# A change to a kernel

A Trainium2 kernel in Tile for eight cores. Each change is traced through the code before it is run; then its result is given, and at the end why.

## The inputs

From the reference program:

~~~python
kernel_name = 'mk_prb_d1_jaxref_r8_367c42'
_drawn_inputs = setup_float32
def setup_float32(seed: int=0):
    np.random.seed(seed)
    _w = jnp.asarray
    def _L0_attn_setup():
        import jax, jax.numpy as jnp
        import numpy as np
        EMBED_DIM = 128
        NUM_HEADS = 16
        D_K = EMBED_DIM // NUM_HEADS
        B, T = (4, 256)
        key = jax.random.key(0)
        k_x, k_wqkv, k_wo = jax.random.split(key, 3)
        x = jax.random.normal(k_x, (B, T, EMBED_DIM), dtype=jnp.float32)
        std = np.sqrt(2.0 / EMBED_DIM).astype(np.float32)
        W_qkv = jax.random.normal(k_wqkv, (EMBED_DIM, 3 * EMBED_DIM), dtype=jnp.float32) * std
        b_qkv = jnp.zeros((3 * EMBED_DIM,), dtype=jnp.float32)
        W_o = jax.random.normal(k_wo, (EMBED_DIM, EMBED_DIM), dtype=jnp.float32) * std
        b_o = jnp.zeros((EMBED_DIM,), dtype=jnp.float32)
        return {'x': x, 'W_qkv': W_qkv, 'b_qkv': b_qkv, 'W_o': W_o, 'b_o': b_o}
    _L0_attn_in = _L0_attn_setup()
    def _L0_ffn_setup():
        import jax, jax.numpy as jnp
        import numpy as np
        B, S, D, F, E, K = (2, 256, 128, 256, 8, 2)
        key = jax.random.key(0)
        ks = jax.random.split(key, 5)
        scale = 0.02
        return {'x': jax.random.normal(ks[0], (B, S, D), dtype=jnp.float32), 'Wg': jax.random.normal(ks[1], (E, D), dtype=jnp.float32) * scale, 'W1': jax.random.normal(ks[2], (E, F, D), dtype=jnp.float32) * scale, 'W2': jax.random.normal(ks[3], (E, F, D), dtype=jnp.float32) * scale, 'W3': jax.random.normal(ks[4], (E, D, F), dtype=jnp.float32) * scale}
    _L0_ffn_in = _L0_ffn_setup()
    _d = {'L0_attn_x': _L0_attn_in['x'], 'L0_attn_W_qkv': _L0_attn_in['W_qkv'], 'L0_attn_b_qkv': _L0_attn_in['b_qkv'], 'L0_attn_W_o': _L0_attn_in['W_o'], 'L0_attn_b_o': _L0_attn_in['b_o'], 'L0_ffn_Wg': _L0_ffn_in['Wg'], 'L0_ffn_W1': _L0_ffn_in['W1'], 'L0_ffn_W2': _L0_ffn_in['W2'], 'L0_ffn_W3': _L0_ffn_in['W3']}
    _x0 = _d['L0_attn_x']
    _d['L0_attn_x'] = jax.random.normal(jax.random.fold_in(jax.random.key(0), 1), (4, 512, 128), dtype=_x0.dtype)
    del _x0
    return _d
def setup_float32(seed=0):
    import zlib
    import numpy as np
    out = dict(_drawn_inputs(seed))
    spreads = {'L0_attn_b_qkv': (0.0, 0.1), 'L0_attn_b_o': (0.0, 0.345)}
    factors = {'L0_ffn_Wg': 8.0, 'L0_ffn_W1': 8.0, 'L0_ffn_W2': 8.0, 'L0_ffn_W3': 8.0}
    for name, (base, spread) in spreads.items():
        noise = np.random.default_rng([zlib.crc32(name.encode()), seed]).standard_normal(out[name].shape)
        drawn = base * np.exp(spread * noise) if base else spread * noise
        out[name] = jnp.asarray(drawn.astype(out[name].dtype))
    for name, factor in factors.items():
        out[name] = (out[name] * factor).astype(out[name].dtype)
    return out
def setup_inputs():
    return {k: jnp.asarray(v).astype(jnp.bfloat16) for k, v in setup_float32(0).items()}
~~~

## The kernel

This version passes the check below.

~~~python
import ml_dtypes
import numpy as np
import concourse.bass as bass
from concourse import mybir
from concourse.kernels.custom_comms.operand import get_peer_info
from concourse.libnrt import ArmIdentity, TRN2_NUM_CORES_PER_NODE
BF = mybir.dt.bfloat16
F32 = mybir.dt.float32
I32 = mybir.dt.int32
ACT = mybir.ActivationFunctionType
ALU = mybir.AluOpType
AX = mybir.AxisListType
ENG = mybir.EngineType
T, D, H, DK, E, F = 512, 128, 16, 8, 8, 256
NEG = -1.0e30
SCALE = float(DK) ** -0.5
SUM_LO, SUM_HI = 1.0e-18, 1.0e18
N_ARMS = 4 * TRN2_NUM_CORES_PER_NODE
def input_shard_spec():
    every = ("core_a", "core_b", "hbm")
    return {
        "L0_attn_x": (("core_a", "core_b"), None, None),
        "L0_ffn_W1": (every, None, None),
        "L0_ffn_W2": (every, None, None),
        "L0_ffn_W3": (every, None, None),
    }
def _chip(arm):
    first = int(arm) // 8 * 8
    cores = [ArmIdentity(k, n=N_ARMS) for k in range(first, first + 8)]
    return [c.pa for c in sorted(cores, key=lambda c: c.logical % 8)]
def _engines(src, dst):
    return get_peer_info(src, dst).peer_dma_mask.bit_count()
def _constants():
    ident = np.eye(128, dtype=np.float32)
    iota = np.tile(np.arange(8, dtype=np.float32), (128, 1))
    hmx = np.zeros((128, 8, 64), np.float32)
    hmx[np.arange(128), (np.arange(128) // DK) % 8, :] = 1.0
    c = np.arange(2)[:, None, None, None]
    k = np.arange(64)[None, :, None, None]
    p = np.arange(2)[None, None, :, None]
    i = np.arange(64)[None, None, None, :]
    keep = (2 * k + c <= 2 * i + p).astype(np.float32).reshape(128, 128)
    q = np.arange(128)[:, None, None, None, None]
    p = np.arange(2)[None, :, None, None, None]
    f = np.arange(2)[None, None, :, None, None]
    c = np.arange(2)[None, None, None, :, None]
    k = np.arange(64)[None, None, None, None, :]
    tri = np.where(128 * f + 2 * k + c > 2 * q + p, NEG, 0.0).astype(np.float32).reshape(128, 2, 256)
    cb = np.concatenate([ident, keep, iota], axis=1)
    return cb, hmx, tri
def kernel(tc, ins, outs):
    nc = tc.nc
    x = ins["L0_attn_x"]
    wqkv, bqkv = ins["L0_attn_W_qkv"], ins["L0_attn_b_qkv"]
    wo, bo = ins["L0_attn_W_o"], ins["L0_attn_b_o"]
    wg, w1, w2, w3 = ins["L0_ffn_Wg"], ins["L0_ffn_W1"], ins["L0_ffn_W2"], ins["L0_ffn_W3"]
    out = outs[0]
    cb_np, hmx_np, tri_np = _constants()
    cb_d = nc.inline_tensor(cb_np.astype(ml_dtypes.bfloat16), name="const_cb")
    hmx_d = nc.inline_tensor(hmx_np.astype(ml_dtypes.bfloat16), name="const_hm")
    tri_d = nc.inline_tensor(tri_np.astype(ml_dtypes.bfloat16), name="const_tri")
    with (
        tc.sbuf_pool(name="sb", bufs=1) as sb,
        tc.psum_pool(name="ps", bufs=2) as ps,
        tc.psum_pool(name="ms", bufs=3) as ms,
        tc.psum_pool(name="ps1", bufs=1) as ps1,
        nc.allow_low_precision(reason="bf16 operands"),
    ):
        order = tc.manual_schedule(engines={ENG.PE, ENG.DVE, ENG.Activation, ENG.Pool})
        order.__enter__()
        x_sb = sb.tile([128, 2, 2, D], BF, name="x_sb")
        nc.sync.dma_start(out=x_sb[:], in_=x[0].rearrange("(a q c) d -> q a c d", a=2, c=2))
        cbt = sb.tile([128, 264], BF, name="cbt")
        nc.sync.dma_start(out=cbt[:], in_=cb_d[:, :])
        ident, iota = cbt[:, 0:128], cbt[:, 256:264]
        keep2 = cbt[:, 128:256].rearrange("k (p i) -> k p i", p=2)
        wqkv_sb = sb.tile([128, 384], BF, name="wqkv_sb")
        nc.scalar.dma_start(out=wqkv_sb[:], in_=wqkv[:, :])
        bqv = sb.tile([128, 2], BF, name="bqv")
        nc.gpsimd.dma_start(out=bqv[:], in_=bqkv.rearrange("(s p) -> p s", s=3)[:, 0::2])
        hmx = sb.tile([128, 8, 64], BF, name="hmx")
        wg_sb = sb.tile([8, D], BF, name="wg_sb")
        nc.gpsimd.dma_start(out=wg_sb[:], in_=wg[:, :])
        wn = sb.tile([128, 3, 2, D], BF, name="wn")
        bo_sb = sb.tile([1, D], BF, name="bo_sb")
        wo_sb = sb.tile([128, D], BF, name="wo_sb")
        tri = sb.tile([128, 2, 256], BF, name="tri")
        nc.sync.dma_start(out=wn[:, 0], in_=w1[0].rearrange("(p s) d -> p s d", s=2))
        nc.sync.dma_start(out=wn[:, 1], in_=w2[0].rearrange("(p s) d -> p s d", s=2))
        nc.sync.dma_start(out=wn[:, 2].rearrange("d s f -> d (s f)"), in_=w3[0])
        nc.sync.dma_start(out=hmx[:], in_=hmx_d[:, :, :])
        nc.sync.dma_start(out=wo_sb[:], in_=wo[:, :])
        nc.sync.dma_start(out=bo_sb[:], in_=bo[:].rearrange("(o d) -> o d", o=1))
        nc.sync.dma_start(out=tri[:], in_=tri_d[:, :, :])
        nc.scalar.preload_act_table_set("natural_log_exp_and_others")
        zero = sb.tile([128, 512], BF, name="zero")
        nc.vector.memset(zero[:], 0.0)
        eps = sb.tile([128, 1], F32, name="eps")
        nc.vector.memset(eps[:], 1e-5)
        ones = sb.tile([128, 128], BF, name="ones")
        nc.vector.memset(ones[:], 1.0)
        pid = nc.vector.partition_id()
        par = nc.vector.snap(pid % 2, min_val=0, max_val=1)
        P = sb.tile([128, 4, H, 4, 64], BF, name="P")
        vaug = sb.tile([128, 4, H, DK + 1], BF, name="vaug")
        recv = sb.tile([128, 4, 2, 2, D], BF, name="recv")
        bq = sb.tile([128, 1], F32, name="bq")
        bv = sb.tile([128, 128], BF, name="bv")
        nc.gpsimd.memset(vaug[:, :, :, DK : DK + 1], 1.0)
        nc.gpsimd.memset(P[:, 1, :, 0, :], 0.0)
        nc.gpsimd.tensor_copy(bq[:], bqv[:, 0:1])
        nc.gpsimd.memset(P[:, 3, :, 2, :], 0.0)
        nc.gpsimd.tensor_copy(bv[:], bqv[:, 1:2].to_broadcast([128, 128]))
        bank = ps1.tile([128, 512], F32, name="bank")
        av = bank[:, 0:288].rearrange("p (a h d) -> p a h d", a=2, h=H)
        av0 = nc.tensor.matmul(
            bank[:], lhsT=zero[:, 0:128], rhs=zero[:], start=True, stop=False, skip_group_check=True,
        )
        def after(ins, first):
            tc.add_manual_dep(
                ins.ins, first.ins.name,
                mybir.DependencyInfo(mybir.DependencyClass.NoSync, mybir.DependencyReason.DATA),
                reason="psum group order",
            )
        def accumulate(dst, first, lhsT, rhs):
            m = nc.tensor.matmul(dst, lhsT=lhsT, rhs=rhs, start=False, stop=False, skip_group_check=True)
            after(m, first)
        def spin(n):
            for _ in range(n):
                accumulate(bank[:, 288:512], av0, zero[:, 0:128], zero[:, 0:224])
        spin(12)
        st = sb.tile([128, 4, 6], F32, name="st")
        mv = sb.tile([128, 2, 2, 2], F32, name="mv")
        lnv = sb.tile([128, 2, 2], F32, name="lnv")
        rstd = sb.tile([128, 2, 2], F32, name="rstd")
        xn = sb.tile([128, 2, 2, D], BF, name="xn")
        for a in range(2):
            for c in range(2):
                nc.vector.bn_stats(st[:, 2 * a + c, :], x_sb[:, a, c, :])
            for c in range(2):
                nc.vector.bn_aggr(mv[:, a, c, :], st[:, 2 * a + c, :])
            nc.scalar.activation(lnv[:, a, :], mv[:, a, :, 1], ACT.Ln, bias=eps[:])
            nc.scalar.activation(rstd[:, a, :], lnv[:, a, :], ACT.Exp, scale=-0.5)
        def apply_norm(a, c):
            nc.vector.tensor_scalar(
                xn[:, a, c, :], x_sb[:, a, c, :], mv[:, a, c, 0:1], rstd[:, a, c : c + 1],
                op0=ALU.subtract, op1=ALU.mult,
            )
        xT = sb.tile([128, 4, 128], BF, name="xT")
        xoT = sb.tile([128, 2, 128], BF, name="xoT")
        tps = [ms.tile([128, 2, 128], BF, name=f"tp{a}", tag="ms") for a in range(2)]
        qps = [ms.tile([128, 128], F32, name="q0", tag="ms"), None]
        kps = [ms.tile([128, 256], F32, name=f"k{a}", tag="ms") for a in range(2)]
        vps = ms.tile([128, 4, H, DK], F32, name="vps", tag="ms")
        qps[1] = ms.tile([128, 128], F32, name="q1", tag="ms")
        wps = ps.tile([128, 6, 128], BF, name="wps", tag="sc")
        rps = ps.tile([128, 5, 128], BF, name="rps", tag="sc")
        def flip_x(a):
            for c in range(2):
                nc.tensor.transpose(tps[a][:, c, :], xn[:, a, c, :], ident)
        def keep_x(a, copy):
            copy(
                xT[:, 2 * a : 2 * a + 2, :].rearrange("p f (c i) -> p f c i", c=2),
                tps[a][:].rearrange("p c (f i) -> p f c i", f=2),
            )
        def own_x(a):
            nc.vector.tensor_copy(
                xoT[:, a, :].rearrange("p (f i) -> p f i", f=2), xT[:, 2 * a : 2 * a + 2, bass.ds(par * 64, 64)]
            )
        KT = sb.tile([128, 512], BF, name="KT")
        qT = sb.tile([128, 256], BF, name="qT")
        QE = sb.tile([128, 8, 4, 64], BF, name="QE")
        def mm_k(a):
            nc.tensor.matmul(
                kps[a][:], lhsT=wqkv_sb[:, 128:256], rhs=xT[:, 2 * a : 2 * a + 2, :],
                start=True, stop=True,
            )
        def mm_q(a):
            nc.tensor.matmul(
                qps[a][:], lhsT=wqkv_sb[:, 0:128], rhs=xoT[:, a, :], start=True, stop=True
            )
        def keep_k(a):
            nc.scalar.copy(KT[:, 256 * a : 256 * a + 256], kps[a][:])
        def keep_q(a):
            nc.vector.tensor_scalar(
                qT[:, 128 * a : 128 * a + 128], qps[a][:], bq[:], None, op0=ALU.add
            )
        def expand_q(t):
            nc.vector.tensor_tensor(
                QE[:, :, t, :], qT[:, 64 * t : 64 * t + 64].unsqueeze(1).to_broadcast([128, 8, 64]), hmx[:],
                op=ALU.mult,
            )
        xo = sb.tile([128, 2, D], BF, name="xo")
        keep = sb.tile([128, 64], BF, name="keep")
        own = sb.tile([128, 2, 2], F32, name="own")
        def scores(j, t):
            s = ps.tile([128, 2, 8, 64], F32, name="s", tag="sc")
            for g in range(2):
                rows = slice(64 * g, 64 * g + 64)
                nc.tensor.matmul(
                    s[:, g, :, :], lhsT=KT[rows, 128 * j : 128 * j + 128], rhs=QE[rows, :, t, :], start=True, stop=True
                )
            nc.scalar.activation(P[:, j, :, t, :], s[:].rearrange("p g h i -> p (g h) i"), ACT.Exp, scale=SCALE)
            if j == t:
                eng = nc.gpsimd if j in (0, 2) else nc.vector
                eng.tensor_tensor(
                    P[:, j, :, t, :], P[:, j, :, t, :], keep[:].unsqueeze(1).to_broadcast([128, H, 64]), op=ALU.mult
                )
        def attend(a, j):
            for h in range(H):
                accumulate(
                    av[:, a, h, :], av0, P[:, j, h, 2 * a : 2 * a + 2, :].rearrange("p t i -> p (t i)"),
                    vaug[:, j, h, :],
                )
        rs = sb.tile([128, 2, H], F32, name="rs")
        at = sb.tile([128, 2, H, DK], BF, name="at")
        good = sb.tile([128, 2, H], BF, name="good")
        def normalize(a):
            nc.vector.reciprocal(rs[:, a, :], av[:, a, :, DK])
            nc.vector.tensor_tensor(
                at[:, a], av[:, a, :, 0:DK], rs[:, a, :].unsqueeze(2).to_broadcast([128, H, DK]), op=ALU.mult
            )
        atT = sb.tile([128, 2, 128], BF, name="atT")
        xr = sb.tile([128, 2, D], F32, name="xr")
        def project():
            atp = ms.tile([128, 2, 128], BF, name="atp", tag="ms")
            for a in range(2):
                nc.tensor.transpose(atp[:, a, :], at[:, a, :, :].rearrange("p h d -> p (h d)"), ident)
            nc.vector.tensor_copy(atT[:], atp[:])
            yo = ms.tile([128, 2, D], F32, name="yo", tag="ms")
            for a in range(2):
                nc.tensor.matmul(yo[:, a, :], lhsT=ones[0:1, :], rhs=bo_sb[:], start=True, stop=False)
                nc.tensor.matmul(yo[:, a, :], lhsT=bv[:], rhs=wo_sb[:], start=False, stop=False)
                nc.tensor.matmul(yo[:, a, :], lhsT=atT[:, a, :], rhs=wo_sb[:], start=False, stop=True)
            nc.vector.tensor_tensor(xr[:], yo[:], xo[:], op=ALU.add)
        rT = sb.tile([128, 5, 128], BF, name="rT")
        wgT = rT[:, 4, 0:8]
        gate = sb.tile([128, 2, 8], BF, name="gate")
        gsb = sb.tile([128, 3, 8], F32, name="gsb")
        sc = sb.tile([128, 2, 8], F32, name="sc")
        m8 = sb.tile([128, 2, 8], F32, name="m8")
        i8 = sb.tile([128, 2, 8], mybir.dt.uint32, name="i8")
        i8f = sb.tile([128, 2, 2], F32, name="i8f")
        dm = sb.tile([128, 2], F32, name="dm")
        e2 = sb.tile([128, 2], F32, name="e2")
        pr = sb.tile([128, 2, 2], F32, name="pr")
        pick = sb.tile([128, 2, 2, 8], F32, name="pick")
        def gating_scores():
            gps = ms.tile([128, 3, 2, 8], F32, name="gps", tag="ms")
            for a in range(2):
                for c in range(2):
                    nc.tensor.matmul(gps[:, a, c, :], lhsT=rT[:, 2 * a + c, :], rhs=wgT, start=True, stop=True)
            nc.tensor.matmul(gps[:, 2, 0, :], lhsT=ones[:], rhs=wgT, start=True, stop=True)
            return gps
        def gating_steps(gps):
            nc.vector.tensor_copy(gsb[:, 0:2, :].unsqueeze(2), gps[:, 0:2, bass.ds(par, 1), :])
            nc.vector.tensor_copy(gsb[:, 2, :], gps[:, 2, 0, :])
            yield
            nc.vector.tensor_tensor(
                sc[:], gsb[:, 2, :].unsqueeze(1).to_broadcast([128, 2, 8]),
                own[:, :, 0].unsqueeze(2).to_broadcast([128, 2, 8]), op=ALU.mult,
            )
            yield
            nc.vector.tensor_tensor(sc[:], gsb[:, 0:2, :], sc[:], op=ALU.subtract)
            yield
            for a in range(2):
                nc.vector.max(m8[:, a, :], sc[:, a, :])
            yield
            nc.vector.tensor_tensor(dm[:], m8[:, :, 1], m8[:, :, 0], op=ALU.subtract)
            for a in range(2):
                nc.vector.max_index(i8[:, a, :], m8[:, a, :], sc[:, a, :])
            yield
            nc.vector.tensor_tensor(dm[:], dm[:], own[:, :, 1], op=ALU.mult)
            nc.vector.tensor_copy(i8f[:], i8[:, :, 0:2])
            yield
        def gating_exp():
            nc.scalar.activation(e2[:], dm[:], ACT.Exp)
        def weight_steps():
            nc.vector.tensor_scalar(pr[:, :, 0], e2[:], 1.0, None, op0=ALU.add)
            nc.vector.tensor_tensor(
                pick[:], iota.unsqueeze(1).unsqueeze(1).to_broadcast([128, 2, 2, 8]),
                i8f[:].unsqueeze(3).to_broadcast([128, 2, 2, 8]), op=ALU.is_equal,
            )
            yield
            nc.vector.reciprocal(pr[:, :, 0], pr[:, :, 0])
            yield
            nc.vector.tensor_tensor(pr[:, :, 1], pr[:, :, 0], e2[:], op=ALU.mult)
            yield
            nc.vector.tensor_tensor(pick[:], pick[:], pr[:].unsqueeze(3).to_broadcast([128, 2, 2, 8]), op=ALU.mult)
            yield
            nc.vector.tensor_tensor(gate[:], pick[:, :, 0, :], pick[:, :, 1, :], op=ALU.add)
        xe = sb.tile([128, E, 2, 128], BF, name="xe")
        def gate_x(half):
            gb = ms.tile([128, 4, 2, 128], BF, name="gb", tag="ms")
            for n in range(4):
                for a in range(2):
                    e = 4 * half + n
                    nc.tensor.transpose(gb[:, n, a, :], gate[:, a, e : e + 1].to_broadcast([128, 128]), ident)
            nc.vector.tensor_tensor(
                xe[:, 4 * half : 4 * half + 4, :, :], gb[:], xoT[:].unsqueeze(1).to_broadcast([128, 4, 2, 128]),
                op=ALU.mult,
            )
        wt = sb.tile([128, 6, 128], BF, name="wt")
        wall = sb.tile([128, E, 6, 128], BF, name="wall")
        for a in range(2):
            for c in range(2):
                nc.tensor.transpose(rps[:, 2 * a + c, :], x_sb[:, a, c, :], ident)
        nc.tensor.transpose(rps[:, 4, 0:8], wg_sb[:], ident[0:8, 0:8])
        for m in range(3):
            for s in range(2):
                blk = wn[:, m].rearrange("d s f -> d (s f)")[:, s::2] if m == 2 else wn[:, m, s, :]
                nc.tensor.transpose(wps[:, 2 * m + s, :], blk, ident)
        apply_norm(0, 0)
        apply_norm(0, 1)
        flip_x(0)
        apply_norm(1, 0)
        apply_norm(1, 1)
        nc.scalar.copy(wt[:], wps[:])
        keep_x(0, nc.vector.tensor_copy)
        own_x(0)
        spin(2)
        flip_x(1)
        mm_k(0)
        mm_q(0)
        keep_k(0)
        keep_x(1, nc.vector.tensor_copy)
        nc.scalar.copy(rT[:, 0:2, :], rps[:, 0:2, :])
        mm_k(1)
        keep_k(1)
        keep_q(0)
        expand_q(0)
        nc.scalar.copy(rT[:, 2:4, :], rps[:, 2:4, :])
        nc.vector.tensor_copy(rT[:, 4, 0:8], rps[:, 4, 0:8])
        nc.vector.tensor_copy(keep[:].unsqueeze(1), keep2[:, bass.ds(par, 1), :])
        with tc.collective(replica_groups=[list(range(8))], shared_outs=[wall[:]], sems=1) as cc:
            (landed,) = cc.sems
            for arm in tc.SwitchCoreId([ENG.Pool], n=N_ARMS):
                rank = arm.logical % 8
                cores = _chip(arm)
                for k in range(8):
                    dst = (rank + k) % 8
                    peer = get_peer_info(arm.pa, cores[dst])
                    cc.remote_dma(
                        wall[:, rank], wt[:], remote_sem=landed, pid=peer.peer_pid,
                        routing_id=peer.peer_routing_id, dma_engine_mask=peer.peer_dma_mask,
                    )
                cc.wait_inc(landed, sum(_engines(c, arm.pa) for c in cores), acquire=[wall[:]])
        nc.gpsimd.memset(recv[:], 0.0)
        def mm_v(j):
            nc.tensor.matmul(vps[:, j, :, :], lhsT=xT[:, j, :], rhs=wqkv_sb[:, 256:384], start=True, stop=True)
        for j in range(4):
            mm_v(j)
        spin(2)
        scores(0, 0)
        expand_q(1)
        scores(1, 1)
        own_x(1)
        mm_q(1)
        gps = gating_scores()
        keep_q(1)
        expand_q(2)
        expand_q(3)
        scores(0, 1)
        nc.vector.tensor_copy(own[:, :, 0].unsqueeze(2), mv[:, :, bass.ds(par, 1), 0])
        nc.vector.tensor_copy(own[:, :, 1].unsqueeze(2), rstd[:, :, bass.ds(par, 1)])
        nc.vector.tensor_copy(vaug[:, :, :, 0:DK], vps[:])
        steps = gating_steps(gps)
        next(steps)
        nc.vector.tensor_copy(xo[:].unsqueeze(2), x_sb[:, :, bass.ds(par, 1), :])
        for _ in steps:
            pass
        scores(2, 2)
        attend(0, 1)
        gating_exp()
        scores(3, 3)
        attend(0, 0)
        for _ in weight_steps():
            pass
        scores(0, 2)
        gate_x(0)
        attend(1, 3)
        scores(0, 3)
        gate_x(1)
        normalize(0)
        scores(1, 2)
        attend(1, 0)
        scores(1, 3)
        def first(a, quad):
            h1 = ps.tile([128, 4, 2, 128], F32, name="h1", tag="sc")
            for n in range(4):
                for s in range(2):
                    nc.tensor.matmul(
                        h1[:, n, s, :], lhsT=wall[:, 4 * quad + n, s, :], rhs=xoT[:, a, :], start=True, stop=True
                    )
            return h1
        def silu(h1, lo, hi):
            sl = sb.tile([128, hi - lo, 2, 128], BF, name="sl", bufs=6)
            nc.scalar.activation(sl[:], h1[:, lo:hi], ACT.Silu)
            return sl
        def second(a, pair):
            h2 = ms.tile([128, 2, 2, 128], F32, name="h2", tag="ms")
            for n in range(2):
                for s in range(2):
                    e = 2 * pair + n
                    nc.tensor.matmul(
                        h2[:, n, s, :], lhsT=wall[:, e, 2 + s, :], rhs=xe[:, e, a, :], start=True, stop=True
                    )
            return h2
        def hidden(sl, h2):
            hid = sb.tile([128, 2, 2, 128], BF, name="hid", bufs=8)
            nc.vector.tensor_tensor(hid[:], sl, h2[:], op=ALU.mult)
            return hid
        def third(a, pair, hid):
            for n in range(2):
                for s in range(2):
                    accumulate(acc[:, a, :], acc0, hid[:, n, s, :], wall[:, 2 * pair + n, 4 + s, :])
        acc = ms.tile([128, 2, D], F32, name="acc", tag="ms")
        acc0 = nc.tensor.matmul(
            acc[:].rearrange("p a d -> p (a d)"), lhsT=zero[:, 0:128], rhs=zero[:, 0:256],
            start=True, stop=False, skip_group_check=True,
        )
        kept = {}
        def keep_second(a, pair):
            h2 = second(a, pair)
            kept[a, pair] = sb.tile([128, 2, 2, 128], BF, name=f"h2_{a}{pair}")
            nc.vector.tensor_copy(kept[a, pair][:], h2[:])
        keep_second(0, 0)
        scores(2, 3)
        attend(1, 1)
        nc.scalar.preload_act_table_set("silu_and_others")
        keep_second(0, 1)
        h00 = first(0, 0)
        attend(1, 2)
        normalize(1)
        nc.vector.tensor_scalar(good[:], av[:, :, :, DK], SUM_LO, None, op0=ALU.is_ge)
        nc.vector.scalar_tensor_tensor(good[:], av[:, :, :, DK], SUM_HI, good[:], op0=ALU.is_le, op1=ALU.mult)
        cnt = sb.tile([1, 1], I32, name="cnt")
        cntf = sb.tile([1, 1], F32, name="cntf")
        keep_second(0, 2)
        h01 = first(0, 1)
        cps = ms.tile([1, 32], F32, name="cps", tag="ms")
        nc.tensor.matmul(cps[:], lhsT=ones[:, 0:1], rhs=good[:].rearrange("p a h -> p (a h)"), start=True, stop=True)
        sl = {}
        sl[0, 0] = silu(h00, 0, 4)
        nc.vector.tensor_reduce(cntf[:], cps[:], axis=AX.X, op=ALU.add)
        keep_second(0, 3)
        nc.vector.tensor_copy(cnt[:], cntf[:])
        hid = {}
        hid[0, 0] = hidden(sl[0, 0][:, 0:2], kept[0, 0])
        hid[0, 1] = hidden(sl[0, 0][:, 2:4], kept[0, 1])
        h10 = first(1, 0)
        sl[0, 1] = silu(h01, 0, 4)
        third(0, 0, hid[0, 0])
        third(0, 1, hid[0, 1])
        project()
        h2 = {}
        h2[1, 0] = second(1, 0)
        hid[0, 2] = hidden(sl[0, 1][:, 0:2], kept[0, 2])
        hid[0, 3] = hidden(sl[0, 1][:, 2:4], kept[0, 3])
        h11 = first(1, 1)
        sl[1, 0] = silu(h10, 0, 4)
        third(0, 2, hid[0, 2])
        third(0, 3, hid[0, 3])
        h2[1, 1] = second(1, 1)
        hid[1, 0] = hidden(sl[1, 0][:, 0:2], h2[1, 0])
        hid[1, 1] = hidden(sl[1, 0][:, 2:4], h2[1, 1])
        h2[1, 2] = second(1, 2)
        third(1, 0, hid[1, 0])
        h2[1, 3] = second(1, 3)
        third(1, 1, hid[1, 1])
        sla = silu(h11, 0, 2)
        slb = silu(h11, 2, 4)
        hid[1, 2] = hidden(sla[:], h2[1, 2])
        third(1, 2, hid[1, 2])
        hid[1, 3] = hidden(slb[:], h2[1, 3])
        third(1, 3, hid[1, 3])
        order.__exit__(None, None, None)
        count = nc.values_load(
            cnt[0:1, 0:1], min_val=0, max_val=4096,
        )
        with tc.If(count < 2 * H * 128):
            with tc.For_i(0, 8, 1) as hh:
                qs = sb.tile([128, 256], BF, name="qs")
                nc.vector.tensor_copy(
                    qs[:].unsqueeze(1), QE[:, bass.ds(hh, 1), :, :].rearrange("p h t i -> p h (t i)")
                )
                for g in range(2):
                    rows = slice(64 * g, 64 * g + 64)
                    for a in range(2):
                        n = 2 * a + 2
                        sf = ps.tile([128, 2, 256], F32, name="sf", tag="sc")
                        nc.tensor.matmul(
                            sf[:, 0 : a + 1].rearrange("q a k -> q (a k)"),
                            lhsT=qs[rows, 128 * a : 128 * a + 128],
                            rhs=KT[rows, 0 : 256 * (a + 1)], start=True, stop=True,
                        )
                        sm = sb.tile([128, 2, 256], F32, name="sm", tag="sm")
                        if a:
                            nc.vector.tensor_copy(sm[:, 0, :], sf[:, 0, :])
                        nc.vector.tensor_tensor(
                            sm[:, a, :].unsqueeze(1), sf[:, a, :].unsqueeze(1),
                            tri[:, bass.ds(par, 1), :], op=ALU.add,
                        )
                        mx = sb.tile([128, 1], F32, name="mx", tag="mx")
                        nc.vector.tensor_reduce(
                            mx[:], sm[:, 0 : a + 1, :].rearrange("q a k -> q (a k)"), axis=AX.X, op=ALU.max
                        )
                        nc.vector.tensor_scalar(mx[:], mx[:], -SCALE, None, op0=ALU.mult)
                        pf = sb.tile([128, 512], BF, name="pf", tag="pf")
                        nc.scalar.activation(
                            pf[:, 0 : 256 * (a + 1)],
                            sm[:, 0 : a + 1, :].rearrange("q a k -> q (a k)"), ACT.Exp, scale=SCALE, bias=mx[:],
                        )
                        pt = ps.tile([128, 4, 128], BF, name="pt", tag="sc")
                        for j in range(n):
                            nc.tensor.transpose(pt[:, j, :], pf[:, 128 * j : 128 * j + 128], ident)
                        pts = sb.tile([128, 4, 128], BF, name="pts", tag="pts")
                        nc.vector.tensor_copy(pts[:, 0:n, :], pt[:, 0:n, :])
                        avf = ps.tile([128, DK + 1], F32, name="avf", tag="sc")
                        for j in range(n):
                            nc.tensor.matmul(
                                avf[:], lhsT=pts[:, j, :],
                                rhs=vaug[:, j, bass.ds(hh + 8 * g, 1), :].rearrange("p h d -> p (h d)"),
                                start=j == 0, stop=j == n - 1,
                            )
                        rf = sb.tile([128, 1], F32, name="rf", tag="rf")
                        nc.vector.reciprocal(rf[:], avf[:, DK : DK + 1])
                        nc.vector.tensor_scalar(
                            at[:, a, bass.ds(hh + 8 * g, 1), :].rearrange("p h d -> p (h d)"), avf[:, 0:DK], rf[:],
                            None, op0=ALU.mult,
                        )
            project()
        o = sb.tile([128, 2, D], BF, name="o")
        nc.vector.tensor_tensor(o[:], acc[:], xr[:], op=ALU.add)
        with tc.collective(
            replica_groups=[list(range(8))], shared_outs=[recv[:]], sems=1
        ) as cc:
            (arrived,) = cc.sems
            for arm in tc.SwitchCoreId([ENG.Pool], n=N_ARMS):
                rank = arm.logical % 8
                cores = _chip(arm)
                if rank:
                    peer = get_peer_info(arm.pa, cores[0])
                    for a in range(2):
                        cc.remote_dma(
                            recv[:, rank // 2, a, rank % 2, :], o[:, a, :], remote_sem=arrived,
                            pid=peer.peer_pid, routing_id=peer.peer_routing_id,
                            dma_engine_mask=peer.peer_dma_mask,
                        )
                else:
                    cc.wait_entry_barrier(synchronizes=[recv[:]])
                    cc.wait_inc(arrived, 2 * sum(_engines(c, arm.pa) for c in cores[1:]), acquire=[recv[:]])
        ov = out.rearrange("b (a q p) d -> q b a p d", a=2, p=2)
        nc.sync.dma_start(out=ov[:, 0, :, 0, :], in_=o[:])
        nc.scalar.dma_start(out=ov[:, 0, :, 1, :], in_=recv[:, 0, :, 1, :])
        nc.sync.dma_start(
            out=ov[:, 1:4].rearrange("q b a p d -> q (b a) (p d)"),
            in_=recv[:, 1:4].rearrange("q b a p d -> q (b a) (p d)"),
        )
~~~

## The check

Each version is built for the chip and then run in the instruction-level simulator with its race detector on. The run must end, and the outputs must be finite and agree with the reference within bounds. A version can fail by a data race, a semaphore race, a deadlock, NaN or inf, wrong values, a read of memory that it has not written, or a refusal by the build. The simulator fills memory that was never written with NaN and refuses most reads of bytes that still belong to an earlier tile. Tile gives a tile its slot at its first write; tiles of one tag take their slots in the order in which the code first writes them, while other ready work may be reordered; a deadlock over slots is found when the kernel is built.

## Change 1, to the kernel above

~~~diff
--- before.py
+++ after.py
@@ -106,11 +106,13 @@
         recv = sb.tile([128, 4, 2, 2, D], BF, name="recv")
         bq = sb.tile([128, 1], F32, name="bq")
         bv = sb.tile([128, 128], BF, name="bv")
+        KT = [sb.tile([128, 512], BF, name=f"KT{g}") for g in range(2)]
         nc.gpsimd.memset(vaug[:, :, :, DK : DK + 1], 1.0)
+        for g in range(2):
+            nc.gpsimd.memset(KT[g][64 - 64 * g : 128 - 64 * g, :], 0.0)
         nc.gpsimd.memset(P[:, 1, :, 0, :], 0.0)
         nc.gpsimd.tensor_copy(bq[:], bqv[:, 0:1])
-        nc.gpsimd.memset(P[:, 3, :, 2, :], 0.0)
-        nc.gpsimd.tensor_copy(bv[:], bqv[:, 1:2].to_broadcast([128, 128]))
+        nc.gpsimd.memset(recv[:], 0.0)
         bank = ps1.tile([128, 512], F32, name="bank")
         av = bank[:, 0:288].rearrange("p (a h d) -> p a h d", a=2, h=H)
         av0 = nc.tensor.matmul(
@@ -154,7 +156,7 @@
         vps = ms.tile([128, 4, H, DK], F32, name="vps", tag="ms")
         qps[1] = ms.tile([128, 128], F32, name="q1", tag="ms")
         wps = ps.tile([128, 6, 128], BF, name="wps", tag="sc")
-        rps = ps.tile([128, 5, 128], BF, name="rps", tag="sc")
+        rps = ps.tile([128, 520], BF, name="rps", tag="sc")
         def flip_x(a):
             for c in range(2):
                 nc.tensor.transpose(tps[a][:, c, :], xn[:, a, c, :], ident)
@@ -167,7 +169,6 @@
             nc.vector.tensor_copy(
                 xoT[:, a, :].rearrange("p (f i) -> p f i", f=2), xT[:, 2 * a : 2 * a + 2, bass.ds(par * 64, 64)]
             )
-        KT = sb.tile([128, 512], BF, name="KT")
         qT = sb.tile([128, 256], BF, name="qT")
         QE = sb.tile([128, 8, 4, 64], BF, name="QE")
         def mm_k(a):
@@ -180,7 +181,9 @@
                 qps[a][:], lhsT=wqkv_sb[:, 0:128], rhs=xoT[:, a, :], start=True, stop=True
             )
         def keep_k(a):
-            nc.scalar.copy(KT[:, 256 * a : 256 * a + 256], kps[a][:])
+            for g in range(2):
+                rows = slice(64 * g, 64 * g + 64)
+                nc.scalar.copy(KT[g][rows, 256 * a : 256 * a + 256], kps[a][rows, :])
         def keep_q(a):
             nc.vector.tensor_scalar(
                 qT[:, 128 * a : 128 * a + 128], qps[a][:], bq[:], None, op0=ALU.add
@@ -196,16 +199,14 @@
         def scores(j, t):
             s = ps.tile([128, 2, 8, 64], F32, name="s", tag="sc")
             for g in range(2):
-                rows = slice(64 * g, 64 * g + 64)
                 nc.tensor.matmul(
-                    s[:, g, :, :], lhsT=KT[rows, 128 * j : 128 * j + 128], rhs=QE[rows, :, t, :], start=True, stop=True
+                    s[:, g, :, :], lhsT=KT[g][:, 128 * j : 128 * j + 128], rhs=QE[:, :, t, :], start=True, stop=True
                 )
             nc.scalar.activation(P[:, j, :, t, :], s[:].rearrange("p g h i -> p (g h) i"), ACT.Exp, scale=SCALE)
-            if j == t:
-                eng = nc.gpsimd if j in (0, 2) else nc.vector
-                eng.tensor_tensor(
-                    P[:, j, :, t, :], P[:, j, :, t, :], keep[:].unsqueeze(1).to_broadcast([128, H, 64]), op=ALU.mult
-                )
+        def mask(j):
+            nc.vector.tensor_tensor(
+                P[:, j, :, j, :], P[:, j, :, j, :], keep[:].unsqueeze(1).to_broadcast([128, H, 64]), op=ALU.mult
+            )
         def attend(a, j):
             for h in range(H):
                 accumulate(
@@ -222,19 +223,20 @@
             )
         atT = sb.tile([128, 2, 128], BF, name="atT")
         xr = sb.tile([128, 2, D], F32, name="xr")
-        def project():
+        def turn():
             atp = ms.tile([128, 2, 128], BF, name="atp", tag="ms")
             for a in range(2):
                 nc.tensor.transpose(atp[:, a, :], at[:, a, :, :].rearrange("p h d -> p (h d)"), ident)
             nc.vector.tensor_copy(atT[:], atp[:])
+        def project():
             yo = ms.tile([128, 2, D], F32, name="yo", tag="ms")
             for a in range(2):
                 nc.tensor.matmul(yo[:, a, :], lhsT=ones[0:1, :], rhs=bo_sb[:], start=True, stop=False)
                 nc.tensor.matmul(yo[:, a, :], lhsT=bv[:], rhs=wo_sb[:], start=False, stop=False)
                 nc.tensor.matmul(yo[:, a, :], lhsT=atT[:, a, :], rhs=wo_sb[:], start=False, stop=True)
             nc.vector.tensor_tensor(xr[:], yo[:], xo[:], op=ALU.add)
-        rT = sb.tile([128, 5, 128], BF, name="rT")
-        wgT = rT[:, 4, 0:8]
+        rT = sb.tile([128, 520], BF, name="rT")
+        wgT = rT[:, 512:520]
         gate = sb.tile([128, 2, 8], BF, name="gate")
         gsb = sb.tile([128, 3, 8], F32, name="gsb")
         sc = sb.tile([128, 2, 8], F32, name="sc")
@@ -249,7 +251,7 @@
             gps = ms.tile([128, 3, 2, 8], F32, name="gps", tag="ms")
             for a in range(2):
                 for c in range(2):
-                    nc.tensor.matmul(gps[:, a, c, :], lhsT=rT[:, 2 * a + c, :], rhs=wgT, start=True, stop=True)
+                    nc.tensor.matmul(gps[:, a, c, :], lhsT=rT[:, 256 * a + 128 * c : 256 * a + 128 * c + 128], rhs=wgT, start=True, stop=True)
             nc.tensor.matmul(gps[:, 2, 0, :], lhsT=ones[:], rhs=wgT, start=True, stop=True)
             return gps
         def gating_steps(gps):
@@ -302,36 +304,38 @@
             )
         wt = sb.tile([128, 6, 128], BF, name="wt")
         wall = sb.tile([128, E, 6, 128], BF, name="wall")
-        for a in range(2):
-            for c in range(2):
-                nc.tensor.transpose(rps[:, 2 * a + c, :], x_sb[:, a, c, :], ident)
-        nc.tensor.transpose(rps[:, 4, 0:8], wg_sb[:], ident[0:8, 0:8])
-        for m in range(3):
+        def flip_w(m):
             for s in range(2):
                 blk = wn[:, m].rearrange("d s f -> d (s f)")[:, s::2] if m == 2 else wn[:, m, s, :]
                 nc.tensor.transpose(wps[:, 2 * m + s, :], blk, ident)
+        for a in range(2):
+            for c in range(2):
+                nc.tensor.transpose(rps[:, 256 * a + 128 * c : 256 * a + 128 * c + 128], x_sb[:, a, c, :], ident)
+        nc.tensor.transpose(rps[:, 512:520], wg_sb[:], ident[0:8, 0:8])
+        flip_w(0)
+        flip_w(1)
         apply_norm(0, 0)
         apply_norm(0, 1)
         flip_x(0)
         apply_norm(1, 0)
         apply_norm(1, 1)
-        nc.scalar.copy(wt[:], wps[:])
+        nc.scalar.copy(wt[:, 0:4], wps[:, 0:4])
+        flip_w(2)
         keep_x(0, nc.vector.tensor_copy)
+        flip_x(1)
+        nc.scalar.copy(wt[:, 4:6], wps[:, 4:6])
+        nc.vector.tensor_copy(keep[:].unsqueeze(1), keep2[:, bass.ds(par, 1), :])
         own_x(0)
-        spin(2)
-        flip_x(1)
         mm_k(0)
         mm_q(0)
         keep_k(0)
         keep_x(1, nc.vector.tensor_copy)
-        nc.scalar.copy(rT[:, 0:2, :], rps[:, 0:2, :])
+        spin(2)
         mm_k(1)
         keep_k(1)
         keep_q(0)
+        nc.vector.tensor_copy(own[:, :, 0].unsqueeze(2), mv[:, :, bass.ds(par, 1), 0])
         expand_q(0)
-        nc.scalar.copy(rT[:, 2:4, :], rps[:, 2:4, :])
-        nc.vector.tensor_copy(rT[:, 4, 0:8], rps[:, 4, 0:8])
-        nc.vector.tensor_copy(keep[:].unsqueeze(1), keep2[:, bass.ds(par, 1), :])
         with tc.collective(replica_groups=[list(range(8))], shared_outs=[wall[:]], sems=1) as cc:
             (landed,) = cc.sems
             for arm in tc.SwitchCoreId([ENG.Pool], n=N_ARMS):
@@ -345,45 +349,56 @@
                         routing_id=peer.peer_routing_id, dma_engine_mask=peer.peer_dma_mask,
                     )
                 cc.wait_inc(landed, sum(_engines(c, arm.pa) for c in cores), acquire=[wall[:]])
-        nc.gpsimd.memset(recv[:], 0.0)
+        nc.gpsimd.memset(P[:, 3, :, 2, :], 0.0)
+        nc.gpsimd.tensor_copy(bv[:], bqv[:, 1:2].to_broadcast([128, 128]))
         def mm_v(j):
             nc.tensor.matmul(vps[:, j, :, :], lhsT=xT[:, j, :], rhs=wqkv_sb[:, 256:384], start=True, stop=True)
         for j in range(4):
             mm_v(j)
-        spin(2)
+        spin(1)
         scores(0, 0)
         expand_q(1)
-        scores(1, 1)
         own_x(1)
         mm_q(1)
+        scores(1, 1)
+        nc.vector.tensor_copy(rT[:], rps[:])
         gps = gating_scores()
         keep_q(1)
+        nc.vector.tensor_copy(own[:, :, 1].unsqueeze(2), rstd[:, :, bass.ds(par, 1)])
         expand_q(2)
+        scores(0, 1)
         expand_q(3)
-        scores(0, 1)
-        nc.vector.tensor_copy(own[:, :, 0].unsqueeze(2), mv[:, :, bass.ds(par, 1), 0])
-        nc.vector.tensor_copy(own[:, :, 1].unsqueeze(2), rstd[:, :, bass.ds(par, 1)])
+        steps = gating_steps(gps)
+        next(steps)
         nc.vector.tensor_copy(vaug[:, :, :, 0:DK], vps[:])
-        steps = gating_steps(gps)
-        next(steps)
+        next(steps)
+        scores(2, 2)
         nc.vector.tensor_copy(xo[:].unsqueeze(2), x_sb[:, :, bass.ds(par, 1), :])
+        next(steps)
+        mask(0)
+        next(steps)
+        scores(3, 3)
+        attend(0, 0)
+        mask(1)
+        next(steps)
+        next(steps)
+        gating_exp()
+        attend(0, 1)
+        scores(0, 2)
+        mask(2)
+        steps = weight_steps()
+        next(steps)
+        mask(3)
+        next(steps)
+        scores(0, 3)
+        normalize(0)
         for _ in steps:
             pass
-        scores(2, 2)
-        attend(0, 1)
-        gating_exp()
-        scores(3, 3)
-        attend(0, 0)
-        for _ in weight_steps():
-            pass
-        scores(0, 2)
+        attend(1, 3)
         gate_x(0)
-        attend(1, 3)
-        scores(0, 3)
-        gate_x(1)
-        normalize(0)
         scores(1, 2)
         attend(1, 0)
+        gate_x(1)
         scores(1, 3)
         def first(a, quad):
             h1 = ps.tile([128, 4, 2, 128], F32, name="h1", tag="sc")
@@ -414,59 +429,59 @@
             for n in range(2):
                 for s in range(2):
                     accumulate(acc[:, a, :], acc0, hid[:, n, s, :], wall[:, 2 * pair + n, 4 + s, :])
-        acc = ms.tile([128, 2, D], F32, name="acc", tag="ms")
-        acc0 = nc.tensor.matmul(
-            acc[:].rearrange("p a d -> p (a d)"), lhsT=zero[:, 0:128], rhs=zero[:, 0:256],
-            start=True, stop=False, skip_group_check=True,
-        )
         kept = {}
         def keep_second(a, pair):
             h2 = second(a, pair)
             kept[a, pair] = sb.tile([128, 2, 2, 128], BF, name=f"h2_{a}{pair}")
             nc.vector.tensor_copy(kept[a, pair][:], h2[:])
         keep_second(0, 0)
+        keep_second(0, 1)
         scores(2, 3)
+        nc.scalar.preload_act_table_set("silu_and_others")
         attend(1, 1)
-        nc.scalar.preload_act_table_set("silu_and_others")
-        keep_second(0, 1)
+        keep_second(0, 2)
         h00 = first(0, 0)
         attend(1, 2)
+        keep_second(0, 3)
+        h01 = first(0, 1)
         normalize(1)
         nc.vector.tensor_scalar(good[:], av[:, :, :, DK], SUM_LO, None, op0=ALU.is_ge)
         nc.vector.scalar_tensor_tensor(good[:], av[:, :, :, DK], SUM_HI, good[:], op0=ALU.is_le, op1=ALU.mult)
         cnt = sb.tile([1, 1], I32, name="cnt")
         cntf = sb.tile([1, 1], F32, name="cntf")
-        keep_second(0, 2)
-        h01 = first(0, 1)
+        sl, hid = {}, {}
+        sl[0, 0] = silu(h00, 0, 4)
+        keep_second(1, 0)
+        turn()
         cps = ms.tile([1, 32], F32, name="cps", tag="ms")
         nc.tensor.matmul(cps[:], lhsT=ones[:, 0:1], rhs=good[:].rearrange("p a h -> p (a h)"), start=True, stop=True)
-        sl = {}
-        sl[0, 0] = silu(h00, 0, 4)
         nc.vector.tensor_reduce(cntf[:], cps[:], axis=AX.X, op=ALU.add)
-        keep_second(0, 3)
-        nc.vector.tensor_copy(cnt[:], cntf[:])
-        hid = {}
         hid[0, 0] = hidden(sl[0, 0][:, 0:2], kept[0, 0])
         hid[0, 1] = hidden(sl[0, 0][:, 2:4], kept[0, 1])
+        nc.vector.tensor_copy(cnt[:], cntf[:])
         h10 = first(1, 0)
         sl[0, 1] = silu(h01, 0, 4)
+        project()
+        acc = ms.tile([128, 2, D], F32, name="acc", tag="ms")
+        acc0 = nc.tensor.matmul(
+            acc[:].rearrange("p a d -> p (a d)"), lhsT=zero[:, 0:128], rhs=zero[:, 0:256],
+            start=True, stop=False, skip_group_check=True,
+        )
+        h2 = {}
+        h2[1, 1] = second(1, 1)
+        h2[1, 2] = second(1, 2)
         third(0, 0, hid[0, 0])
         third(0, 1, hid[0, 1])
-        project()
-        h2 = {}
-        h2[1, 0] = second(1, 0)
         hid[0, 2] = hidden(sl[0, 1][:, 0:2], kept[0, 2])
         hid[0, 3] = hidden(sl[0, 1][:, 2:4], kept[0, 3])
         h11 = first(1, 1)
         sl[1, 0] = silu(h10, 0, 4)
         third(0, 2, hid[0, 2])
         third(0, 3, hid[0, 3])
-        h2[1, 1] = second(1, 1)
-        hid[1, 0] = hidden(sl[1, 0][:, 0:2], h2[1, 0])
+        hid[1, 0] = hidden(sl[1, 0][:, 0:2], kept[1, 0])
         hid[1, 1] = hidden(sl[1, 0][:, 2:4], h2[1, 1])
-        h2[1, 2] = second(1, 2)
+        h2[1, 3] = second(1, 3)
         third(1, 0, hid[1, 0])
-        h2[1, 3] = second(1, 3)
         third(1, 1, hid[1, 1])
         sla = silu(h11, 0, 2)
         slb = silu(h11, 2, 4)
@@ -492,7 +507,7 @@
                         nc.tensor.matmul(
                             sf[:, 0 : a + 1].rearrange("q a k -> q (a k)"),
                             lhsT=qs[rows, 128 * a : 128 * a + 128],
-                            rhs=KT[rows, 0 : 256 * (a + 1)], start=True, stop=True,
+                            rhs=KT[g][rows, 0 : 256 * (a + 1)], start=True, stop=True,
                         )
                         sm = sb.tile([128, 2, 256], F32, name="sm", tag="sm")
                         if a:
@@ -529,6 +544,7 @@
                             at[:, a, bass.ds(hh + 8 * g, 1), :].rearrange("p h d -> p (h d)"), avf[:, 0:DK], rf[:],
                             None, op0=ALU.mult,
                         )
+            turn()
             project()
         o = sb.tile([128, 2, D], BF, name="o")
         nc.vector.tensor_tensor(o[:], acc[:], xr[:], op=ALU.add)
~~~

### Trace

Step 1. The hunks in order.
- `KT` becomes two tiles, `KT0` and `KT1`. The Pool clears half of each, `memset(recv)` moves before the first collective, and the `P[:,3,:,2,:]` memset and the `bv` copy leave this place.
- `rps` becomes [128, 520], tag `sc`.
- `keep_k` makes two ACT copies per `a`.
- `scores` contracts over 128 rows, and the masks move to `mask(j)` on DVE.
- `project` is split into `turn` (tile `atp`) and `project` (tile `yo`).
- `rT` and `wgT` become flat.
- The weight transposes become `flip_w(m)`, and `wt` is copied in two parts. `keep` and `own[:,:,0]` are filled earlier.
- After the collective come the Pool memset of `P[:,3,:,2,:]` and the `bv` copy.
- The gating, weight, score and attend order is new, with one `rT` copy.
- `acc` is first written after `yo`, and `kept[1,0]` replaces `h2[1,0]`.
- The fallback uses `KT[g][rows]` and calls `turn()` and `project()`.

Step 2. Are all bytes of `KT` written, and is the arithmetic the same? The memset `KT[g][64 - 64 * g : 128 - 64 * g, :]` covers rows 64..127 for g=0 and rows 0..63 for g=1. `keep_k` fills rows `64 * g : 64 * g + 64`, columns 0..255 and then 256..511. Every row is written before `scores(0,0)`. With g=0, rows 64..127 multiply finite `QE` by 0.0, so the sum equals the old 64-row one. The fallback's `KT[g][rows]` meets `qs[rows]` on the same partitions. Names differ by `g`; `kept` already holds several untagged tiles of different names live in one bufs=1 pool, so KT0 and KT1 do not share a slot.

Step 3. Operand rules. The ACT reads PSUM rows 64..127 into the same SBUF rows. The Pool memsets touch SBUF only. `rps` takes 1040 bytes, one bank; the last transpose fills 512:520 and the four others fill 0:512, so the whole-tile copy `rT[:] <- rps[:]` reads only written bytes. Runs are even and begin on 4-byte boundaries, which is where the Trainium skill's PSUM page says a 2-byte transpose lands each element at its own address. `rT[:, 256a+128c : +128]` equals the old block `2a+c`.

Step 4. `wps` is read in part while a part is still to be written. `copy(wt[:, 0:4], wps[:, 0:4])` follows `flip_w(0)` and `flip_w(1)`; `flip_w(2)` writes 4:6 of the same bank after it, then the ACT copies 4:6. Does PE writing against ACT reading collide? Both are accesses of one tile, and Tile serializes two engines on one bank. The PE waits for the ACT, whose earlier Ln and Exp need only DVE statistics, so no cycle arises. The collective sends `wt` after both copies.

Step 5. Slots of `sc` (two). First writes: `rps`, `wps`, then s00, s11, s01 and so on. `rps` now lives until the DVE `rT` copy, which the text places after `scores(1,1)`. Can PE wait for ever? s00 may take the slot of `wps`, and s11 that of s00 once its Exp has run. Should s00 instead wait for `rps`, the DVE work before the `rT` copy is `expand_q(0)`, `expand_q(1)` and `own_x(1)`, which need q0 and `xT`, both produced by PE before s00. Either choice makes progress.

Step 6. Slots of `ms` (three). Early: tp0, tp1, k0; q0 needs tp0 freed by `keep_x(0)`, k1 needs tp1 freed by `keep_x(1)`, vps needs k0, q1 needs q0, gps needs k1. All those readers precede on DVE or ACT. Late: gb, gb, h2(0,0) to h2(0,3), h2(1,0), atp, cps, yo, acc, h2(1,1), h2(1,2), h2(1,3).
- cps waits for the h2(0,3) copy, yo for the h2(1,0) copy, acc for the `atT` copy.
- h2(1,1) waits for the `cntf` reduce, h2(1,2) for the `xr` add. The DVE reaches `xr` after hid(0,0) and hid(0,1), which need `silu(h00)`; PE has issued h00 well before.
- h2(1,3) waits for hid(1,1), which needs `silu(h10)`; h10 was issued earlier on PE.
`acc` stays until `o`; the fallback's atp and yo have the two other slots. This closes without a cycle.

Step 7. The generators. `gating_steps` yields six times. The calls are one after creation, one after `vaug`, one after `xo`, one after `mask(0)`, two after `mask(1)`: six. The sixth performs `dm * own[:,:,1]` and the `i8f` copy, and `gating_exp` follows. `own[:,:,0]` is written before the second call and `own[:,:,1]` before the sixth. `weight_steps` yields four times: two calls, then `for _ in steps` runs pr1, pick and finally `gate`. Both `gate_x` calls come later. No statement is left unrun.

Step 8. Does any `attend` read `P` before its mask? `mask(0)` precedes `attend(0,0)`, which also needs `scores(0,1)`: present. `mask(1)` precedes `attend(0,1)`. `mask(3)` precedes `attend(1,3)`, and `mask(2)` precedes `attend(1,2)`. All ten scores and all six attends are there. `vaug` is copied before the first attend. `keep` is filled before any mask.

Step 9. `P[:,3,:,2,:]` is cleared by the Pool after the collective wait. `attend(1,3)` reads it later in the text, so a dependency orders it. PE then waits on the arrival of all cores' weights; the sends read only `wt`, which precedes every attend, so there is likely no cross-core cycle. `bv` is first read in `project`.

Step 10. `memset(recv)` earlier: can it meet a remote write? Remote writes into `recv` belong to the second collective, with `wait_entry_barrier(synchronizes=[recv[:]])` on rank 0. The memset moves earlier still and stays ahead of that collective, whose `shared_outs` names `recv`.

Step 11. Bank `bank`. `normalize(0)` reads after `attend(0,1)`, then `attend(1,3)` writes the same bank; Tile's same-bank order holds them apart. The DVE reaches `normalize(0)` after `mask(2)`, the first weight step (needing `e2`, ACT after the exponent of s33) and `mask(3)`. PE needs none of the later DVE results to issue s33 or `attend(0,1)`; s03 needs only a slot freed by ACT. No loop. `acc0` is defined before the first `third`, and its bits are set before accumulation; no other group uses that bank while `acc` lives.

Step 12. Activation order: the last Exp of the main path, `scores(2,3)`, precedes `preload_act_table_set("silu_and_others")`. `hidden(sl[1,0][:,0:2], kept[1,0])` uses experts 0 and 1, matching pair 0; `h2[1,1]` goes with 2:4. In the fallback, `turn()` rereads the rewritten `at` before `project()`. Added SBUF is about 2 KiB.

Step 13. Nothing found leads to a failure. The riskiest new access is the late release of `rps` beside the score tiles; it is closed by `nc.vector.tensor_copy(rT[:], rps[:])` having no predecessor that needs a score. The forecast is a pass, with slot order the main residual doubt.

Verdict before the run: it passes the check (chance of passing: 85 in 100).

### Result

The version passed the check.

## Why change 1 passed

A near version read memory that it had not written, or went out of bounds:

~~~text
concourse.bass_interp.WorkerFailure: Worker process crashed during simulation: 1 (exit code 1), 2 (exit code 1), 3 (exit code 1), 4 (exit code 1), 5 (exit code 1), 6 (exit code 1), 7 (exit code 1), 8 (exit code 1)
Worker 1 raised RuntimeError: Attempt to read data for psum tensor rps_193 (id: 10) accessed memory that's partially uninitialized
(The other workers' errors are in this exception's `raised`, and on stderr.)
~~~

From that version to this one:

~~~diff
--- before.py
+++ after.py
@@ -157,5 +157,5 @@
         qps[1] = ms.tile([128, 128], F32, name="q1", tag="ms")
         wps = ps.tile([128, 6, 128], BF, name="wps", tag="sc")
-        rps = ps.tile([128, 5, 128], BF, name="rps", tag="sc")
+        rps = ps.tile([128, 520], BF, name="rps", tag="sc")
         def flip_x(a):
             for c in range(2):
@@ -236,6 +236,6 @@
                 nc.tensor.matmul(yo[:, a, :], lhsT=atT[:, a, :], rhs=wo_sb[:], start=False, stop=True)
             nc.vector.tensor_tensor(xr[:], yo[:], xo[:], op=ALU.add)
-        rT = sb.tile([128, 5, 128], BF, name="rT")
-        wgT = rT[:, 4, 0:8]
+        rT = sb.tile([128, 520], BF, name="rT")
+        wgT = rT[:, 512:520]
         gate = sb.tile([128, 2, 8], BF, name="gate")
         gsb = sb.tile([128, 3, 8], F32, name="gsb")
@@ -252,5 +252,5 @@
             for a in range(2):
                 for c in range(2):
-                    nc.tensor.matmul(gps[:, a, c, :], lhsT=rT[:, 2 * a + c, :], rhs=wgT, start=True, stop=True)
+                    nc.tensor.matmul(gps[:, a, c, :], lhsT=rT[:, 256 * a + 128 * c : 256 * a + 128 * c + 128], rhs=wgT, start=True, stop=True)
             nc.tensor.matmul(gps[:, 2, 0, :], lhsT=ones[:], rhs=wgT, start=True, stop=True)
             return gps
@@ -311,6 +311,6 @@
         for a in range(2):
             for c in range(2):
-                nc.tensor.transpose(rps[:, 2 * a + c, :], x_sb[:, a, c, :], ident)
-        nc.tensor.transpose(rps[:, 4, 0:8], wg_sb[:], ident[0:8, 0:8])
+                nc.tensor.transpose(rps[:, 256 * a + 128 * c : 256 * a + 128 * c + 128], x_sb[:, a, c, :], ident)
+        nc.tensor.transpose(rps[:, 512:520], wg_sb[:], ident[0:8, 0:8])
         flip_w(0)
         flip_w(1)
~~~

The easiest place to break was the merged copy `nc.vector.tensor_copy(rT[:], rps[:])`, which reads all of `rps`. In the near version `rps` was `[128, 5, 128]`, or 640 columns. Four transposes of `x_sb` fill blocks 0 to 3, and the `wg_sb` transpose fills only `rps[:, 4, 0:8]`. Columns 8 to 127 of block 4, 120 columns, are never written, so a whole-tile read touches them. The message names that tile: "psum tensor rps_193 ... partially uninitialized". It does not name the reading instruction, but this copy is the only instruction that reads `rps`.

The passing version declares `rps = ps.tile([128, 520], BF, name="rps", tag="sc")`. The four transposes fill 0:512 and `rps[:, 512:520]` fills the rest, so no column is left over. `rT` and `wgT = rT[:, 512:520]` follow the same layout, and the slices `256 * a + 128 * c` equal the old block `2 * a + c`.

The original kernel kept the 5-block tile but copied only written parts: `rps[:, 0:2, :]`, `rps[:, 2:4, :]` and `rps[:, 4, 0:8]`. The deciding rule, that a read of PSUM bytes never written is refused, comes from the message and the stated check. In the near version the extra columns would reach only `rT` bytes that `gating_scores` does not read; its effect on a chip was not run.

The trace in hindsight. Step 3 decided it: 0:512 plus 512:520 covers the tile, so the whole copy "reads only written bytes". Step 13 gave more weight to the late release of `rps`, although the near version broke on coverage.

Step 9 is false: "after the collective wait" and "PE then waits on the arrival of all cores' weights". `cc.wait_inc` executes nothing here and holds no engine; later accesses of `wall` wait for the count. The `P` memset, and `attend(1,3)` after it, do not wait for the weights. PE first needs them at `second` in `keep_second(0, 0)`.

Step 5 is loose in saying that PE produces `xT`: the DVE writes it in `keep_x` from PE's transposes. Those copies also come before `scores(0, 0)` and need no score, so the conclusion stands.

The pass settles, for the build and simulator, the slot-order doubt of steps 5, 6 and 13.

To carry over. When several partial copies of a PSUM tile are merged into one whole-tile copy, add up the columns that the producers write and compare them with the declared shape.
